# A change to a kernel

A Trainium2 kernel in raw Bass. Each change is traced through the code before it is run; then its result is given, and at the end why.

## The inputs

From the reference program:

~~~python
kernel_name = 'mk_seq_postln_d1_jaxref_r4_0ffbc5'
_drawn_inputs = setup_inputs
def setup_inputs(seed: int=0):
    np.random.seed(seed)
    _w = jnp.asarray
    def _L0_attn_setup():
        import math
        import jax, jax.numpy as jnp
        import numpy as np
        NUM_HEAD = 16
        EMB = 512
        HEAD_DIM = EMB // NUM_HEAD
        B, T = (2, 512)
        def get_slopes(n):
            start = 2 ** (-2 ** (-(math.log2(n) - 3)))
            return np.array([start * start ** i for i in range(n)], dtype=np.float32)
        key = jax.random.key(seed)
        ks = jax.random.split(key, 5)
        x = jax.random.normal(ks[0], (B, T, EMB), jnp.float32)
        def w(k, scale=0.02):
            return jax.random.normal(k, (EMB, EMB), jnp.float32) * scale
        return {'x': x, 'Wq': w(ks[1]), 'bq': jnp.zeros((EMB,), jnp.float32), 'Wk': w(ks[2]), 'bk': jnp.zeros((EMB,), jnp.float32), 'Wv': w(ks[3]), 'bv': jnp.zeros((EMB,), jnp.float32), 'Wo': w(ks[4], scale=0.02 / math.sqrt(24)), 'bo': jnp.zeros((EMB,), jnp.float32)}
    _L0_attn_in = _L0_attn_setup()
    def _L0_ffn_setup():
        import jax, jax.numpy as jnp
        import numpy as np
        D_MODEL = 512
        D_FF = 2048
        N_EXPERTS = 4
        B, S = (2, 512)
        key = jax.random.key(seed)
        ks = jax.random.split(key, 6)
        scale = 0.02
        return {'hidden_states': jax.random.normal(ks[0], (B, S, D_MODEL), dtype=jnp.float32), 'Wr': jax.random.normal(ks[1], (D_MODEL, N_EXPERTS), dtype=jnp.float32) * scale, 'br': jnp.zeros((N_EXPERTS,), dtype=jnp.float32), 'Wg': jax.random.normal(ks[2], (N_EXPERTS, D_MODEL, D_FF), dtype=jnp.float32) * scale, 'Wu': jax.random.normal(ks[3], (N_EXPERTS, D_MODEL, D_FF), dtype=jnp.float32) * scale, 'Wd': jax.random.normal(ks[4], (N_EXPERTS, D_FF, D_MODEL), dtype=jnp.float32) * scale}
    _L0_ffn_in = _L0_ffn_setup()
    _d = {'L0_attn_x': _L0_attn_in['x'], 'L0_attn_Wq': _L0_attn_in['Wq'], 'L0_attn_bq': _L0_attn_in['bq'], 'L0_attn_Wk': _L0_attn_in['Wk'], 'L0_attn_bk': _L0_attn_in['bk'], 'L0_attn_Wv': _L0_attn_in['Wv'], 'L0_attn_bv': _L0_attn_in['bv'], 'L0_attn_Wo': _L0_attn_in['Wo'], 'L0_attn_bo': _L0_attn_in['bo'], 'L0_ffn_Wr': _L0_ffn_in['Wr'], 'L0_ffn_br': _L0_ffn_in['br'], 'L0_ffn_Wg': _L0_ffn_in['Wg'], 'L0_ffn_Wu': _L0_ffn_in['Wu'], 'L0_ffn_Wd': _L0_ffn_in['Wd']}
    _x0 = _d['L0_attn_x']
    _d['L0_attn_x'] = jax.random.normal(jax.random.fold_in(jax.random.key(seed), 1), (4, 512, 512), dtype=_x0.dtype)
    del _x0
    return _d
def setup_inputs(seed=0):
    import zlib
    import numpy as np
    out = dict(_drawn_inputs(seed))
    spreads = {'L0_attn_bq': (0.0, 0.8),
     'L0_attn_bk': (0.0, 0.8),
     'L0_attn_bv': (0.0, 0.8),
     'L0_attn_bo': (0.0, 0.1),
     'L0_ffn_br': (0.0, 0.394)}
    factors = {'L0_attn_Wq': 8.0, 'L0_attn_Wk': 8.0, 'L0_attn_Wv': 4.601, 'L0_attn_Wo': 3.733}
    for name, (base, spread) in spreads.items():
        noise = np.random.default_rng([zlib.crc32(name.encode()), seed]).standard_normal(out[name].shape)
        drawn = base * np.exp(spread * noise) if base else spread * noise
        out[name] = jnp.asarray(drawn.astype(out[name].dtype))
    for name, factor in factors.items():
        out[name] = (out[name] * factor).astype(out[name].dtype)
    return out
~~~

## The kernel

This version passes the check below. Parts that the changes do not touch are left out, as marked.

~~~python
import math
from collections import deque
from contextlib import ExitStack
import numpy as np
import concourse.bass as bass
from concourse import mybir
F32 = mybir.dt.float32
F32R = mybir.dt.float32r
I32 = mybir.dt.int32
U32 = mybir.dt.uint32
ALU = mybir.AluOpType
ACT = mybir.ActivationFunctionType
AX_X = mybir.AxisListType.X
P = 128
# ... lines 15 to 24 left out
NS = NT + NE - 1
# ... lines 26 to 29 left out
EPS = 1e-5
# ... lines 31 to 58 left out
DOWN_AFTER = (8, 9)
PAIRS = [tuple(s for s in (s0, s0 + 1) if s < NS) for s0 in range(0, NS, 2)]
NPAIR = len(PAIRS)
# ... lines 62 to 94 left out
        self.number, self.bank, self.before, self.act_number = {}, {}, {}, {}
# ... lines 96 to 101 left out
    def add(self, job, banks, bank=None):
# ... lines 103 to 107 left out
        self.before[job] = self.used.get(bank)
# ... lines 109 to 117 left out
def make_plan():
# ... lines 119 to 193 left out
    for u in range(STEPS):
# ... lines 195 to 207 left out
        if u < WORK:
# ... lines 209 to 230 left out
            if step == KQ_STEP and 0 < g < NG - 1:
                if g == 1:
                    queue.extend([("K", 2), ("Q", 2), ("V", 1, 0)])
                else:
# ... lines 235 to 237 left out
                    queue.extendleft(reversed(first + [("K", g + 1), ("Q", g + 1)]))
# ... lines 239 to 266 left out
def build(nc, x, Wq, bq, Wk, bk, Wv, bv, Wo, bo, Wr, br, Wg, Wu, Wd,
# ... lines 268 to 273 left out
    with ExitStack() as ctx:
        ctx.enter_context(nc.allow_non_contiguous_dma(reason="small vectors laid across partitions"))
        def semaphore(name):
# ... lines 277 to 307 left out
        mhalf = keep.put("mhalf", [P, 2], F32)
        y_sum = keep.put("y_sum", [P, NPAIR], F32)
        y_mean = keep.put("y_mean", [P, NPAIR, 2], F32)
        y_mom = keep.put("y_mom", [P, NPAIR, 3], F32)
        y_var = keep.put("y_var", [P, NPAIR, 2], F32)
        y_rstd = keep.put("y_rstd", [P, NPAIR, 2], F32)
        y_shift = keep.put("y_shift", [P, NPAIR], F32)
# ... lines 315 to 358 left out
        before = early.put("before", [P, P], F32)
# ... lines 360 to 427 left out
        s_fst, s_fmv, s_fsq = semaphore("final_stats"), semaphore("final_moments"), semaphore("final_squares")
        s_fmean, s_fshift = semaphore("final_mean"), semaphore("final_shift")
        s_even, s_odd = semaphore("even_rows_done"), semaphore("odd_rows_done")
        s_fvar, s_frstd = semaphore("final_variance"), semaphore("final_rstd")
# ... lines 432 to 464 left out
        def sync(sp):
# ... lines 466 to 565 left out
            for c in range(NC):
                for pr in range(NPAIR):
# ... lines 568 to 575 left out
        def tensor(pe):
# ... lines 577 to 769 left out
            def up_pair(c, pr):
                idx = c * NPAIR + pr
                bank = banks[U_BANKS[idx % 3]]
                if c == 0:
                    for s in (PAIRS[pr] if pr == 0 else ()) + (PAIRS[pr + 1] if pr + 1 < NPAIR else ()):
# ... lines 775 to 782 left out
                for n, s in enumerate(PAIRS[pr]):
# ... lines 784 to 796 left out
            def transpose_pair(c, pr):
                idx = c * NPAIR + pr
# ... lines 799 to 802 left out
                for n in range(len(PAIRS[pr])):
                    mm = pe.transpose(bank[:, n * P:(n + 1) * P], h_tok[:, idx % 2, n, :], ident[:, :])
                mm.then_inc(s_hT, 1)
            def down_slot(c, s):
                idx = c * NS + s
                bank = banks[D_BANKS[idx % 3]]
                pe.wait_ge(s_hTlo, c * NPAIR + s // 2 + 1)
# ... lines 810 to 819 left out
            for c in range(NC - 1):
                for pr in range(NPAIR):
# ... lines 822 to 824 left out
                for s in range(NS):
                    down_slot(c, s)
                    if s == 1:
                        transpose_pair(c, NPAIR - 1)
            for pr in range(NPAIR):
# ... lines 830 to 832 left out
                for done_pr in DOWN_WITH.get(pr, ()):
                    for s in PAIRS[done_pr]:
                        down_slot(NC - 1, s)
            transpose_pair(NC - 1, NPAIR - 1)
            for pr in DOWN_AFTER:
                for s in PAIRS[pr]:
                    down_slot(NC - 1, s)
        def scalar(act):
# ... lines 841 to 923 left out
            def split_up(c, e):
                idx = c * NE + e
                act.wait_ge(s_upraw[idx % NUPS], 32 * (idx // NUPS + 1))
                if c:
                    act.wait_ge(s_up, c * NPAIR)
# ... lines 929 to 972 left out
            def row_squares(n):
# ... lines 974 to 977 left out
                act.activation(res[:, 0, :], x1_row(T0 + n), ACT.Square, scale=D ** -0.5, bias=y_mean[:, n, 1:2],
                               accum_out=y_mom[:, n, 2:3]).then_inc(s_lsq, 1)
# ... lines 980 to 1002 left out
            def gate_pair(c, pr):
                idx, m = c * NPAIR + pr, len(PAIRS[pr])
# ... lines 1005 to 1009 left out
            def transposed_pair(c, pr):
                idx, m = c * NPAIR + pr, len(PAIRS[pr])
# ... lines 1012 to 1016 left out
            def final_squares(pr):
                if len(PAIRS[pr]) == 2:
                    s = PAIRS[pr][1]
# ... lines 1020 to 1023 left out
                    act.activation(squares[:, :], y[:, s, :], ACT.Square, scale=D ** -0.5, bias=y_mean[:, pr, 1:2],
                                   accum_out=y_mom[:, pr, 2:3]).then_inc(s_fsq, 1)
            def final_row(pr):
                if len(PAIRS[pr]) == 2:
                    s = PAIRS[pr][1]
                    act.wait_ge(s_frstd, pr + 1)
                    act.activation(y_shift[:, pr:pr + 1], y_mean[:, pr, 0:1], ACT.Copy,
                                   scale=y_rstd[:, pr, 1:2]).then_inc(s_fshift, 1)
                    act.wait_ge(s_fshift, pr + 1)
                    act.activation(y[:, s, :], y[:, s, :], ACT.Identity, scale=y_rstd[:, pr, 1:2],
                                   bias=y_shift[:, pr:pr + 1]).then_inc(s_odd, 1)
            for c in range(NC):
                for pr in range(NPAIR):
                    if c == 0:
                        for s in (PAIRS[pr] if pr == 0 else ()) + (PAIRS[pr + 1] if pr + 1 < NPAIR else ()):
# ... lines 1039 to 1056 left out
                for s in range(NS if c + 1 < NC else 0):
                    if s % 3 == 0 and s // 3 < NE:
                        split_up(c + 1, s // 3)
                    if s == 1:
                        transposed_pair(c, NPAIR - 1)
            transposed_pair(NC - 1, NPAIR - 1)
            for pr in DOWN_WITH[NPAIR - 1]:
                final_squares(pr)
            for pr in DOWN_WITH[NPAIR - 1]:
                final_row(pr)
            for pr in DOWN_AFTER:
                final_squares(pr)
            for pr in DOWN_AFTER:
                final_row(pr)
        def vector(dve):
# ... lines 1072 to 1145 left out
            def unit_masked(u):
# ... lines 1147 to 1154 left out
                dve.tensor_tensor(blocks, blocks, causal[:, :].unsqueeze(1).to_broadcast([P, len(starts), P]),
# ... lines 1156 to 1209 left out
            step(dve.tensor_tensor(rt(EQ), logits[:, :, :], mx.unsqueeze(2).to_broadcast([P, NT, NE]), ALU.is_equal))
            step(dve.tensor_tensor(rt(DIFF), logits[:, :, :], mx.unsqueeze(2).to_broadcast([P, NT, NE]), ALU.subtract))
            assert steps[0] == R_DIFF
            step(dve.tensor_tensor(rt(POS), rt(EQ), hot_order[:, :].unsqueeze(1).to_broadcast([P, NT, NE]), ALU.mult))
            step(dve.tensor_reduce(taken, rt(POS), AX_X, ALU.max))
            step(dve.tensor_tensor(hot_pad[:, NT - 1:, :], rt(POS), taken.unsqueeze(2).to_broadcast([P, NT, NE]), ALU.is_equal))
# ... lines 1216 to 1226 left out
            step(dve.tensor_tensor(full, count.unsqueeze(2).to_broadcast([P, NE, NT]),
                                   small[:, C_FULL:C_FULL + NT].unsqueeze(1).to_broadcast([P, NE, NT]), ALU.is_gt))
# ... lines 1229 to 1234 left out
            step(dve.tensor_tensor(rt(POS), banks[0][:, 0:NT * NE].rearrange("p (t e) -> p t e", e=NE),
                                   begins.unsqueeze(1).to_broadcast([P, NT, NE]), ALU.add))
# ... lines 1237 to 1240 left out
            step(dve.tensor_tensor(inside[:, :, :], position.unsqueeze(2).to_broadcast([P, NT, SW + 1]),
                                   small[:, C_FIRST:C_FIRST + SW + 1].unsqueeze(1).to_broadcast([P, NT, SW + 1]), ALU.is_ge))
# ... lines 1243 to 1246 left out
            step(dve.tensor_tensor(placed[:, :, 0, :], inside[:, :, 0:SW],
                                   small[:, C_TOKEN:C_TOKEN + NT].unsqueeze(2).to_broadcast([P, NT, SW]), ALU.mult))
            assert steps[0] == R_LANE
            for n in range(QT):
                tiles = slice(n * NB, (n + 1) * NB)
                dve.tensor_tensor(lane_hot[:, tiles, :], small[:, C_LANE:C_LANE + P].unsqueeze(1).to_broadcast([P, NB, P]),
                                  lane_of[:, tiles].unsqueeze(2).to_broadcast([P, NB, P]), ALU.is_equal).then_inc(s_route, 1)
# ... lines 1254 to 1258 left out
            step(dve.tensor_tensor(past, small[:, C_SLOT:C_SLOT + NS].unsqueeze(2).to_broadcast([P, NS, NE - 1]),
                                   ends[:, 0:NE - 1].unsqueeze(1).to_broadcast([P, NS, NE - 1]), ALU.is_ge))
# ... lines 1261 to 1277 left out
                dve.tensor_tensor(down_w[1][:, e, :], down_raw[:, idx % NDS, :], down_w[0][:, e, :].bitcast(F32),
                                  ALU.subtract).then_inc(s_dlo, 1)
            def gate_pair(c, pr):
                idx, m = c * NPAIR + pr, len(PAIRS[pr])
                gu = banks[U_BANKS[idx % 3]][:, 0:m * 2 * P].rearrange("p (s g f) -> p s g f", s=m, g=2)
                dve.wait_ge(s_silu, idx + 1)
                if idx >= 2:
                    dve.wait_ge(s_hT, idx - 1)
                for n, s in enumerate(PAIRS[pr]):
                    hh = dve.scalar_tensor_tensor(h_tok[:, idx % 2, n, :], gu[:, n, 1, :], row_weight[:, s:s + 1],
                                                  silu[:, idx % 2, n, :], ALU.mult, ALU.mult)
                hh.then_inc(s_h, 1)
            def transposed_pair(c, pr):
                idx, m = c * NPAIR + pr, len(PAIRS[pr])
                dve.wait_ge(s_hThi, idx + 1)
                dve.tensor_tensor(hT_lo[:, 2 * pr:2 * pr + m, :].rearrange("p s f -> p (s f)"),
                                  banks[T_BANKS[idx % 2]][:, 0:m * P],
                                  hT_hi[:, 2 * pr:2 * pr + m, :].rearrange("p s f -> p (s f)").bitcast(F32),
                                  ALU.subtract).then_inc(s_hTlo, 1)
            def add_down(c, s):
                idx = c * NS + s
                dve.wait_ge(s_down, idx + 1)
                if c:
                    dve.wait_ge(s_y, idx - NS + 1)
                dve.tensor_tensor(y[:, s, :], banks[D_BANKS[idx % 3]][:, :], y[:, s, :], ALU.add).then_inc(s_y, 1)
            def final_pair(pr):
                c = NC - 1
                for s in PAIRS[pr]:
                    idx = c * NS + s
                    if s % 2 == 0:
                        add_down(c, s)
                    else:
                        dve.wait_ge(s_down, idx + 1)
                        dve.wait_ge(s_y, idx - NS + 1)
                        dve.tensor_tensor_reduce(out=y[:, s, :], in0=banks[D_BANKS[idx % 3]][:, :], in1=y[:, s, :],
                                                 scale=1.0, scalar=0.0, op0=ALU.add, op1=ALU.add,
                                                 accum_out=y_sum[:, pr:pr + 1]).then_inc(s_y, 1)
                s = PAIRS[pr][0]
                dve.wait_ge(s_y, c * NS + s + 1)
                dve.bn_stats(stats[:, pr % 2, :], y[:, s, :]).then_inc(s_fst, 1)
                dve.wait_ge(s_fst, pr + 1)
                dve.bn_aggr(y_mom[:, pr, 0:2], stats[:, pr % 2, :]).then_inc(s_fmv, 1)
            def final_row(pr):
                s = PAIRS[pr][0]
                dve.wait_ge(s_frstd, pr + 1)
                dve.tensor_scalar(y[:, s, :], y[:, s, :], y_mom[:, pr, 0:1], y_rstd[:, pr, 0:1],
                                  ALU.subtract, ALU.mult).then_inc(s_even, 1)
            for c in range(NC):
                for pr in range(NPAIR):
                    if c == 0:
                        for s in (PAIRS[pr] if pr == 0 else ()) + (PAIRS[pr + 1] if pr + 1 < NPAIR else ()):
                            split_rows(s)
                    if pr < 2 and c == NC - 1:
                        split_down(c, 2 * pr)
                        split_down(c, 2 * pr + 1)
                    gate_pair(c, pr)
                    if pr >= 1:
                        transposed_pair(c, pr - 1)
                    if pr < NE and c < NC - 1:
                        split_down(c, pr)
                    if c == NC - 1:
                        for done_pr in DOWN_WITH.get(pr - 1, ()):
                            final_row(done_pr)
                        for done_pr in DOWN_WITH.get(pr, ()):
                            final_pair(done_pr)
                for s in range(NS if c + 1 < NC else 0):
                    if s == 0:
                        dve.wait_ge(s_uphi, (c + 1) * NE * KT + 1)
                        dve.tensor_tensor(up_w[1][0][:, 0, :],
                                          up_raw[:, (c + 1) * NE % NUPS, 0, :, :].rearrange("p g f -> p (g f)"),
                                          up_w[0][0][:, 0, :].bitcast(F32), ALU.subtract).then_inc(s_uplo_dve, 1)
                    add_down(c, s)
                    if s == 1:
                        transposed_pair(c, NPAIR - 1)
            transposed_pair(NC - 1, NPAIR - 1)
            for pr in DOWN_AFTER:
                final_pair(pr)
                for done_pr in DOWN_WITH[NPAIR - 1] if pr == DOWN_AFTER[0] else ():
                    final_row(done_pr)
            for pr in DOWN_AFTER:
                final_row(pr)
        def gpsimd(pool):
            pool.memset(mhalf[:, :], -0.5)
            pool.memset(ones[:, :], 1.0)
            for e in range(NE):
                pool.memset(hot_order[:, e:e + 1], float(NE - e))
            pool.memset(hot_pad[:, :, :].bitcast(F32), 0.0).then_inc(s_set, 1)
            pool.wait_ge(s_set, 1)
            for n in range(2):
                for j in range(QT):
                    pool.tensor_copy(v[:, n, j, :, HD], ones[:, 0:2 * GH]).then_inc(s_vones, 1)
            def scale_q(part):
                cols = columns(WQ, part)
                pool.wait_ge(s_w[WQ, part], 16)
                pool.tensor_tensor(w_raw[:, WQ, :, cols], w_raw[:, WQ, :, cols],
                                   qscale[:, cols].unsqueeze(1).to_broadcast([P, KT, cols.stop - cols.start]),
                                   ALU.mult).then_inc(s_wq, 1)
            def split_weight(n):
                cols = columns(n, 1)
                pool.wait_ge(s_whi, w_count[n, 1])
                pool.tensor_tensor(w_lo[n][:, :, cols], w_raw[:, n, :, cols], w_hi[n][:, :, cols].bitcast(F32),
                                   ALU.subtract).then_inc(s_wlo1, 1)
            pool.wait_ge(s_qscale, 16)
            scale_q(0)
            pool.wait_ge(s_const, 16 * 4)
            pool.tensor_tensor(bias_col[:, 1, :], bias_col[:, 1, :], small[:, C_QSCALE:C_QSCALE + KT],
                               ALU.mult).then_inc(s_bq, 1)
            for h in range(NH):
                pool.tensor_scalar(key_bias[:, h, :], small[:, C_TOKEN:C_TOKEN + QT], -float(P + CENTRE), SLOPE[h],
                                   ALU.add, ALU.mult)
            pool.tensor_scalar(row_shift[:, :], small[:, C_TOKEN:C_TOKEN + 1], -float(P), float(P + CENTRE),
                               ALU.mult, ALU.add).then_inc(s_keyset, 1)
            scale_q(1)
            split_weight(WK)
            split_weight(WQ)
            split_weight(WV)
            pool.wait_ge(s_w[WO, 0], 16)
            pool.tensor_copy(w_hi[WO][:, :, :], w_raw[:, WO, :, :]).then_inc(s_wo_hi, 1)
            pool.wait_ge(s_wo_hi, 1)
            pool.tensor_tensor(w_lo[WO][:, :, :], w_raw[:, WO, :, :], w_hi[WO][:, :, :].bitcast(F32),
                               ALU.subtract).then_inc(s_wo, 1)
            pool.wait_ge(s_const2, 16 * 5)
            pool.tensor_copy(wr_split[:, :, 0, :], wr[:, :, :]).then_inc(s_wr_hi, 1)
            pool.wait_ge(s_wr_hi, 1)
            pool.tensor_tensor(wr_split[:, :, 1, :], wr[:, :, :], wr_split[:, :, 0, :].bitcast(F32),
                               ALU.subtract).then_inc(s_wr, 1)
            pool.wait_ge(s_set, 1)
            pool.tensor_copy(before_r[:, :], before[:, :])
            pool.tensor_copy(ones_r[:, :], ones[:, :]).then_inc(s_counting, 1)
            pool.wait_ge(s_ident, 16)
            pool.tensor_tensor(causal[:, :], before[:, :], ident[:, :], ALU.add).then_inc(s_summed, 1)
            pool.wait_ge(s_summed, 1)
            pool.tensor_scalar(causal[:, :], causal[:, :], -1.0, -MASKED, ALU.add, ALU.mult).then_inc(s_keyset, 1)
            pool.wait_ge(s_wlo, WV + 1)
            pool.wait_ge(s_wlo1, WV + 1)
            bv_cols = bias_col[:, 2, :].unsqueeze(2).to_broadcast([P, KT, P])
            pool.tensor_copy(oT_hi[:, :, :], bv_cols).then_inc(s_bv_hi, 1)
            pool.wait_ge(s_bv_hi, 1)
            pool.tensor_tensor(oT_lo[:, :, :], bv_cols, oT_hi[:, :, :].bitcast(F32), ALU.subtract).then_inc(s_bv, 1)
            def add_bias_to_x(b, j):
                if j == 0:
                    pool.wait_ge(s_side_dve, max(done("bv_wo", 0), xT_count[b]))
                pool.tensor_tensor(x_tok[:, (b + 1) % 2, j, :], x_tok[:, (b + 1) % 2, j, :], bo_row[:, :],
                                   ALU.add).then_inc(s_xbo, 1)
            def inverse_deviation(t):
                if t < T0:
                    pool.wait_ge(s_mv, t + 1)
                    variance = mv[:, t % 2, 1:2]
                else:
                    pool.wait_ge(s_lsq, t - T0 + 1)
                    variance = y_mom[:, t - T0, 2:3]
                pool.tensor_scalar(rstd[:, t % 2, 0:1], variance, EPS, None, ALU.add).then_inc(s_var, 1)
                pool.wait_ge(s_var, t + 1)
                pool.tensor_tensor(rstd[:, t % 2, 1:2], rstd[:, t % 2, 0:1], mhalf[:, 0:1], ALU.pow).then_inc(s_rstd, 1)
            def head_values(hd):
                g, h = divmod(hd, GH)
                b, m = divmod(g, GPB)
                if hd == 0:
                    pool.wait_ge(s_wo, 1)
                    pool.wait_ge(s_counting, 1)
                pool.wait_ge(s_inv, hd + 1)
                pool.wait_ge(s_pvsum, hd + 1)
                if b >= 2 and g % GPB == 0 and h == 0:
                    pool.wait_ge(s_side, done("OT", (b - 2) * QT + QT - 1))
                pool.tensor_tensor(o_tok[:, b % 2, :, m * P + h * HD:m * P + (h + 1) * HD], pv_sum[:, hd % 2, :, :],
                                   row_inv[:, hd % 2, :].unsqueeze(2).to_broadcast([P, QT, HD]), ALU.mult).then_inc(s_o, 1)
            def unit_low(u):
                n = sum(width for _, _, width in key_spans(KEY_TILES[u % PER_HEAD]))
                pool.wait_ge(s_pThi, u + 1)
                pool.tensor_tensor(pT_lo[:, u % NP, 0:n], probs[:, u % NP, 0:n],
                                   pT_hi[:, u % NP, 0:n].bitcast(F32), ALU.subtract).then_inc(s_pTlo, 1)
            def split_up(c, e, parts=range(KT)):
                idx = c * NE + e
                for k in parts:
                    if c and e == 0 and k == 0:
                        continue
                    pool.wait_ge(s_uphi, idx * KT + k + 1)
                    pool.tensor_tensor(up_w[1][k][:, e, :], up_raw[:, idx % NUPS, k, :, :].rearrange("p g f -> p (g f)"),
                                       up_w[0][k][:, e, :].bitcast(F32), ALU.subtract).then_inc(s_uplo, 1)
            for u in range(STEPS):
                if LAG < u <= U + LAG:
                    unit_low(u - LAG - 1)
                if u in plan.moments_at:
                    inverse_deviation(plan.moments_at[u])
                for b in range(NB):
                    first = b * GPB * PER_GROUP - 1 if b else PER_GROUP
                    if first <= u < first + QT:
                        add_bias_to_x(b, u - first)
                for e, step in enumerate(UP_STEPS):
                    if 0 <= u - U + PER_GROUP - step < KT:
                        split_up(0, e, [u - U + PER_GROUP - step])
                if is_head_step(u, VL + PER_HEAD + 1):
                    head_values((u - VL - PER_HEAD - 1) // PER_HEAD)
            head_values(NB * NH - 1)
            split_up(0, NUPS)
            for t in range(T0, NT):
                inverse_deviation(t)
            for e in range(NUPS + 1, NE):
                split_up(0, e)
            pool.wait_ge(s_side, kqv_done)
            pool.memset(tile_counts[:, :, 0:NT // 2, :], 0.0).then_inc(s_zeros, 1)
            pool.wait_ge(s_route, R_COUNT)
            pool.wait_ge(s_zeros, 1)
            for n in range(4):
                a, b, back = n % 2, (n + 1) % 2, NT // 2 - 2 ** n
                if n:
                    pool.wait_ge(s_before, n)
                    pool.wait_ge(s_route, R_COUNT + 1)
                pool.tensor_tensor(tile_counts[:, b, NT // 2:, :], tile_counts[:, a, NT // 2:, :],
                                   tile_counts[:, a, back:back + NT, :], ALU.add).then_inc(s_before, 1)
            pool.wait_ge(s_route, R_PLACE)
            for n in range(2):
                pool.tensor_tensor(placed[:, :, 1 + n, :], inside[:, :, 0:SW],
                                   weight_split[:, n, :].bitcast(F32).unsqueeze(2).to_broadcast([P, NT, SW]),
                                   ALU.mult).then_inc(s_placed, 1)
            pool.wait_ge(s_route, R_ROWS)
            for t in range(NT - NX, NT):
                pool.wait_ge(s_x1[t % NX], x1_count(t))
            for s in range(NS):
                if s >= AHEAD:
                    pool.wait_ge(s_xsT, s - AHEAD + 1)
                pool.indirect_dma_start(
                    out=y[:, s, :], out_offset=None, in_=x1_dram,
                    in_offset=bass.IndirectOffsetOnAxis(ap=row_token[:, s:s + 1].bitcast(U32), axis=0),
                    bounds_check=NT * P - 1, oob_is_err=False).then_inc(s_rows[s], 16)
            def final_deviation(pr):
                m = len(PAIRS[pr])
                pool.wait_ge(s_fmv, pr + 1)
                if m == 2:
                    pool.wait_ge(s_fsq, pr + 1)
# ... lines 1508 to 1513 stand in the diff
                else:
                    pool.wait_ge(s_odd, s // 2 + 1)
                pool.indirect_dma_start(
                    out=out_rows, out_offset=bass.IndirectOffsetOnAxis(ap=out_token[:, s:s + 1].bitcast(U32), axis=0),
                    in_=y[:, s, :], in_offset=None, bounds_check=NT * P - 1,
                    oob_is_err=False).then_inc(s_out, 16)
            for c in range(1, NC):
                for e in range(NE):
# ... lines 1522 to 1533 stand in the diff
            pool.wait_ge(s_out, 16 * NS)
        block = ctx.enter_context(nc.Block())
        block.sync(sync)
        block.gpsimd(gpsimd)
        block.scalar(scalar)
        block.tensor(tensor)
        block.vector(vector)
_INS = ["x", "Wq", "bq", "Wk", "bk", "Wv", "bv", "Wo", "bo"]
_FFN = ["Wr", "br", "Wg", "Wu", "Wd"]
def constants():
    p, c = np.arange(P)[:, None], np.arange(SEQ)[None, :]
    dist = np.where(c - (SEQ - P) > p, MASKED, c - (SEQ - 1)).astype(np.float32)
    scale = np.array([1.0 / (math.sqrt(HD) * s) for s in slopes()], np.float32)
    per_col = np.repeat(scale, HD)
    small = np.zeros((P, N_SMALL), np.float32)
    small[:, C_FULL:C_FULL + NT] = np.arange(NT) * P
    small[:, C_SLOT:C_SLOT + NS] = np.arange(NS)
    small[:, C_TOKEN:C_TOKEN + NT] = np.arange(NT)[None, :] * P + p + 1
    small[:, C_FIRST:C_FIRST + SW + 1] = np.arange(SW + 1) * P
    small[:, C_LANE:C_LANE + P] = np.arange(P) - P
    small[:, C_QSCALE:C_QSCALE + KT] = per_col.reshape(KT, P).T
    return {
        "c_ident": np.eye(P, dtype=np.float32),
        "c_dist": dist,
        "c_before": (p < np.arange(P)[None, :]).astype(np.float32),
        "c_small": small,
        "c_qscale": np.broadcast_to(per_col, (P, D)).copy(),
    }
def kernel(**inputs):
    import concourse.bacc as _bacc
    from concourse.bass_utils import run_bass_kernel_spmd as _run
    nc = _bacc.Bacc("TRN2", target_bir_lowering=False, num_devices=1)
    arrays, args = {}, []
    named = [(n, inputs[f"L0_attn_{n}"]) for n in _INS] + [(n, inputs[f"L0_ffn_{n}"]) for n in _FFN]
    for name, a in named + list(constants().items()):
        a = np.ascontiguousarray(a)
        arrays[f"in_{name}_dram"] = a
        args.append(nc.dram_tensor(f"in_{name}_dram", a.shape, mybir.dt.from_np(a.dtype), kind="ExternalInput").ap())
    out = nc.dram_tensor("out_dram", (NB, SEQ, D), F32, kind="ExternalOutput").ap()
    build(nc, *args, out)
    r = _run(nc, [arrays], core_ids=[0])
    return r.results[0]["out_dram"]
~~~

## The check

Each version is built for the chip and then run in the instruction-level simulator with its race detector on. The run must end, and the outputs must be finite and agree with the reference within bounds. A version can fail by a data race, a semaphore race, a deadlock, NaN or inf, wrong values, a read of memory that it has not written, or a refusal by the build. The simulator fills memory that was never written with NaN and refuses most reads of bytes that still belong to an earlier tile. The race detector takes semaphore waits and drains, with what follows from them, as order. Queue order serves between TensorE's matmuls and transposes, except in the row-tile case below; on another engine it does not order a compute instruction's write after an earlier compute instruction's read, whatever the distance. It also counts as data races, when nothing orders them, two engines on one PSUM bank and 32-partition quadrant, reads included; two matmuls from different row tiles of one tiling mode into one bank and quadrant; and two Pool instructions in which different Q7 cores both read or both write the same 16 partitions, the cores being counted from each operand's start partition. A wait on an engine's compute instruction covers its earlier compute instructions. Most reads of SBUF or PSUM bytes last written under another tensor's name are refused, padding included.

## Change 1, to the kernel above

~~~diff
--- before.py
+++ after.py
@@ -1508,6 +1508,14 @@
                 pool.tensor_scalar(y_var[:, pr, 0:m], y_mom[:, pr, 1:1 + m], EPS, None, ALU.add).then_inc(s_fvar, 1)
                 pool.wait_ge(s_fvar, pr + 1)
                 pool.tensor_tensor(y_rstd[:, pr, 0:m], y_var[:, pr, 0:m], mhalf[:, 0:m], ALU.pow).then_inc(s_frstd, 1)
+            def last_deviations():
+                a, b = DOWN_AFTER
+                pool.wait_ge(s_fmv, b + 1)
+                pool.wait_ge(s_fsq, a + 1)
+                pool.tensor_scalar(y_var[:, a:b + 1, 0:2], y_mom[:, a:b + 1, 1:3], EPS, None, ALU.add).then_inc(s_fvar, 1)
+                pool.wait_ge(s_fvar, a + 1)
+                pool.tensor_tensor(y_rstd[:, a:b + 1, 0:2], y_var[:, a:b + 1, 0:2],
+                                   mhalf[:, 0:2].unsqueeze(1).to_broadcast([P, 2, 2]), ALU.pow).then_inc(s_frstd, 2)
             def final_store(s):
                 if s % 2 == 0:
                     pool.wait_ge(s_even, s // 2 + 1)
@@ -1522,12 +1530,11 @@
                     split_up(c, e)
             for pr in range(DOWN_AFTER[0]):
                 final_deviation(pr)
-                for s in PAIRS[pr - 1] if pr else ():
-                    final_store(s)
-            for s in reversed(PAIRS[DOWN_AFTER[0] - 1]):
-                final_store(s)
-            for pr in DOWN_AFTER:
-                final_deviation(pr)
+                if pr:
+                    final_store(PAIRS[pr - 1][1])
+                final_store(PAIRS[pr][0])
+            final_store(PAIRS[DOWN_AFTER[0] - 1][1])
+            last_deviations()
             for pr in DOWN_AFTER:
                 for s in PAIRS[pr]:
                     final_store(s)
~~~

### Trace

1. The diff, hunk by hunk.
- Hunk 1 adds `last_deviations()`. It reads `y_mom[:, a:b + 1, 1:3]`, writes `y_var` and `y_rstd` at `[:, a:b + 1, 0:2]`, and reads `mhalf` broadcast. It waits on `s_fmv`, `s_fsq` and `s_fvar`, adds 1 to `s_fvar` and 2 to `s_frstd`.
- Hunk 2 reorders the Pool stores so that the even row of pair pr goes out after `final_deviation(pr)` in the same pass of the loop, behind the odd row of pair pr - 1. It replaces the two separate deviations of `DOWN_AFTER` by one call. No PSUM bank is touched.

2. Sizes. The input is (4, 512, 512), so there are 2048 tokens, 16 tiles of 128, and NT = 16. There are 4 experts, so `NS = NT + NE - 1` = 19. `PAIRS` is built with `if s < NS` over s0 = 0, 2, ..., 18. That gives (0,1), ..., (16,17), (18,), so NPAIR = 10 and `PAIRS[9]` has one slot. `DOWN_AFTER = (8, 9)` gives a = 8, b = 9.

3. Are all stores still issued once? In the loop over pr = 0..7:
- pr = 0: deviation 0, store 0.
- pr = 1: deviation 1, stores 1 and 2.
- pr = 4: deviation 4, stores 7 and 8.
- pr = 7: deviation 7, stores 13 and 14.

After it comes store 15, then `last_deviations()`, then 16, 17, 18. That is 19 stores, and `pool.wait_ge(s_out, 16 * NS)` expects exactly 304. The count agrees.

4. Can the new store order lock Pool against VectorE or ScalarE? The early even store waits `s_even >= s // 2 + 1`. For s = 8 that is 5, reached by VectorE's `final_row(4)`, which waits `s_frstd >= 5`. `final_deviation(4)` has already been issued by then. If `DOWN_WITH` puts two pairs on one step, VectorE runs their `final_row` in turn. The first needs only its own rstd, and Pool issues the next deviation after that even store. `final_pair` waits on `s_down`, `s_y` and `s_fst`, none of which Pool raises here. The matmul side frees its banks by lines partly left out. For pair 7, ScalarE runs `final_squares` of the `DOWN_WITH[NPAIR - 1]` pairs and then their `final_row`. Store 15 waits `s_odd >= 8`, reached there without needing pairs 8 or 9. VectorE issues `final_pair(8)` ahead of that group's rows, but it needs only down products of slots 16 and 17. No cycle appears on the printed lines.

5. Semaphore values in `last_deviations`. Eight calls of `final_deviation` leave `s_fvar` = 8 and `s_frstd` = 8.
- `pool.wait_ge(s_fmv, 10)`: VectorE's `bn_aggr` adds 1 for each pair, including pair 9, so 10 is reached.
- `pool.wait_ge(s_fsq, 9)`: `final_squares` increments only under `if len(PAIRS[pr]) == 2`, so pairs 0..8 give 9. Waiting for 10 would have hung; 9 does not.
- `s_fvar` goes to 9 and the wait is for a + 1 = 9.
- `s_frstd` goes from 8 to 10. `final_row(8)` waits for 9 and VectorE's `final_row(9)` waits for 10. Both are met by the one `pow`, which wrote both pairs' values.

The skill's overview page says compute semaphores step by 1. Is a step of 2 a trouble? The Trainium skill does not describe a refusal of another compute increment, so a little doubt stays. As for the order, VectorE must reach `final_pair(9)` before Pool starts. It does, since `final_row(8)` comes after both `final_pair` calls. ScalarE runs both `final_squares` before its `final_row(8)`. No deadlock comes from the merge.

6. Operand shapes. `y_mom[:, 8:10, 1:3]` is [P, 2, 2] with steps 3 and 1, `y_var[:, 8:10, 0:2]` is [P, 2, 2], and the broadcast `mhalf` is [P, 2, 2]. All are fp32 in SBUF, which GPSIMD can reach, and all partitions come from dim 0. `mhalf` was written at the head of `gpsimd`. The `y_var` read follows the `s_fvar` wait, so the read after write across Q7 cores is ordered too.

7. Who wrote each of the four elements that the new `tensor_scalar` reads in every partition?
- `y_mom[:, 8, 1]`: `bn_aggr(y_mom[:, pr, 0:2], ...)` for pr = 8, covered by `s_fmv`.
- `y_mom[:, 8, 2]`: `final_squares(8)`, `accum_out=y_mom[:, pr, 2:3]`, covered by `s_fsq >= 9`.
- `y_mom[:, 9, 1]`: `bn_aggr` for pr = 9, covered by `s_fmv >= 10`.
- `y_mom[:, 9, 2]`: `final_squares(9)` does nothing, because `len(PAIRS[9])` is 1. `bn_aggr` stops before index 2.

The earlier code read `y_mom[:, pr, 1:1 + m]` with m = 1 for pair 9, so this element was never touched.

8. Is there another writer of `y_mom[:, 9, 2]`? `row_squares(n)` writes `y_mom[:, n, 2:3]` for tile T0 + n, read back by `inverse_deviation(t)` as `y_mom[:, t - T0, 2:3]` for t from T0 to 15. Index 9 would need T0 <= 6. The value of T0 is in a left-out line. The branch serves the tiles whose deviation is issued after the attention steps, `for t in range(T0, NT)`, while the earlier ones go through `plan.moments_at`. Ten of sixteen tiles held back would be odd; a handful fits. A memset of `y_mom` is not printed in `gpsimd`; lines of the other engines are partly hidden.

9. What the read does. With no writer, the element is the NaN fill, and the check names a read of unwritten memory as a failure. The consequence downstream would be `y_var[:, 9, 1]` and `y_rstd[:, 9, 1]` as NaN. Neither is used: VectorE's `final_row(9)` takes `y_rstd[:, 9, 0:1]` and ScalarE skips pair 9. The output would stay correct, so the fault is in the read itself, on every schedule.

10. Remaining place: buffer reuse by early stores. Each store reads `y[:, s, :]` after its row is final, and no later printed line writes that slot in the last chunk. This closes on the `s_even` and `s_odd` waits.

11. Weighing. Semaphore counts, store count and shapes hold. The merged rectangle 2 x 2 covers the missing odd half of the one-slot pair 9. The forecast is a refused read of `y_mom[:, 9, 2:3]`, met at the new `tensor_scalar` before any NaN reaches an output. The remaining chance of passing rests on a hidden initialisation or a small T0.

Verdict before the run: it reads memory that it has not written, or goes out of bounds (chance of passing: 10 in 100).

### Result

The version read memory that it had not written, or went out of bounds.

~~~text
RuntimeError: Attempt to read data for sbuf tensor y_mom_70 (id: 27) accessed memory that's partially uninitialized
~~~

## Trying a fix

Steps 7 to 9 found this: the message's `y_mom` is the operand of the merged `tensor_scalar`, whose unwritten part is `y_mom[:, 9, 2:3]`. A repair that keeps the merged call must supply a finite, ordered value there; one memset before the `s_set` increment does so.

~~~diff
--- before.py
+++ after.py
@@ -1359,4 +1359,5 @@
         def gpsimd(pool):
             pool.memset(mhalf[:, :], -0.5)
+            pool.memset(y_mom[:, NPAIR - 1, 2:3], 0.0)
             pool.memset(ones[:, :], 1.0)
             for e in range(NE):
~~~

The memset gives the missing element a value, and Pool's own wait on `s_set` orders it before the merged read. The spare lane then computes the power of 0.0 plus `EPS`, which is finite and unused. No semaphore count or space changes. The remaining risk is a fault hidden behind the refused read: the broadcast `mhalf`, the step of 2 on `s_frstd`, or a left-out line that the new store order upsets. These look sound. Chance of passing: 90 in 100.

The patched version passed the check.

The pass confirms that the unwritten element was the only fault the check stopped on; it was not run on a chip. The patch cures the fault for the check: the element is now written, and Pool's existing wait on `s_set` orders that before the read. It adds no wait and gives up nothing of the change, at the price of one small memset. Two narrower `tensor_scalar` calls in `last_deviations` would not be enough alone: they would leave `y_var[:, 9, 1]` unwritten, and the merged `pow` reads it, so the `pow` would have to be narrowed as well.

## Why change 1 failed

The deciding rule comes from the check's text: a version can fail by a read of memory that it has not written; for this `tensor_scalar` it did, although the result is not used. Before the change, the width `1:1 + m` in `final_deviation` kept the read off the missing element, with m = 1 for the one-slot pair. The memset supplies no statistic, as pair 9 has no odd row to take one from.

By the code, a chip's output would not be harmed, since the arbitrary value goes only into `y_var[:, 9, 1]` and `y_rstd[:, 9, 1]`, and `final_row` uses neither on either engine; not run.

On a chip. Only the checker objects to this; by the code and the pages no harm to the result on a chip follows (not run).

The trace in hindsight. Step 7 decided the case by listing a writer for each of the four elements, and step 9 holds in that the bad lane is unused. Step 8 rested on the left-out value of T0 and on unseen lines for a hidden initialisation; the message settles that something in the region read was unwritten, and the pass of the patched version that it was this element. Step 4 relied on `DOWN_WITH`, also left out. The doubt in step 5 about `then_inc(s_frstd, 2)` is settled for the build and simulator by that pass, which also supports the store order of step 4. Neither is settled for a chip.

To carry over. When per-item calls with a variable width such as `1:1 + m` are merged into one rectangular operand, list the writer of every element in the rectangle, above all for the short last item.
